# A change to a kernel

A Trainium2 kernel in raw Bass. Each change is traced through the code before it is run; then its result is given, and at the end why.

## The inputs

From the reference program:

~~~python
kernel_name = 'mk_xattn_seq_d2_seqx_r4_65af5c'
~~~

The reference program's inputs, by name, type and shape:

~~~text
x: float32 [4, 1024, 256]
ctx_1024: float32 [4, 154, 256]
L0_xattn_Wq1: float32 [256, 256]
L0_xattn_Wkv1: float32 [256, 512]
L0_xattn_Wo1: float32 [256, 256]
L0_xattn_bo1: float32 [256]
L0_xattn_Wq2: float32 [256, 256]
L0_xattn_Wkv2: float32 [256, 512]
L0_xattn_Wo2: float32 [256, 256]
L0_xattn_bo2: float32 [256]
L0_xattn_Wff1: float32 [256, 2048]
L0_xattn_bff1: float32 [2048]
L0_xattn_Wff2: float32 [1024, 256]
L0_xattn_bff2: float32 [256]
L0_xattn_ln1_s: float32 [256]
L0_xattn_ln1_b: float32 [256]
L0_xattn_ln2_s: float32 [256]
L0_xattn_ln2_b: float32 [256]
L0_xattn_ln3_s: float32 [256]
L0_xattn_ln3_b: float32 [256]
L1_xattn_Wq: float32 [256, 256]
L1_xattn_bq: float32 [256]
L1_xattn_Wk: float32 [256, 256]
L1_xattn_bk: float32 [256]
L1_xattn_Wv: float32 [256, 256]
L1_xattn_bv: float32 [256]
~~~

## The kernel

This version passes the check below. Parts that the changes do not touch are left out, as marked.

~~~python
from contextlib import ExitStack
import concourse.bass as bass
from concourse import mybir
F32 = mybir.dt.float32
BF16 = mybir.dt.bfloat16
ALU = mybir.AluOpType
ACT = mybir.ActivationFunctionType
AX_X = mybir.AxisListType.X
P = 128
B, S, D = 4, 1024, 256
H, DH = 16, 16
KD = D // P
CTX = 154
CT = CTX // 2
NCT = B * 2
CH = 256
TT = CH // P
NCH = B * S // CH
G = 4
W = P // G
NG = B * H // G
QH, QW = 2, 512
KT = S // P
STEPS = QH * KT
SLOTS = 2 * STEPS
NQ = S // P
PAIRS = G * NQ
FF = 4 * D
FM = FF // P
EPS = 1e-5
SCALE = 64 ** -0.5
GELU_A = 1.702
PART_AT = ((0, 1, 2), (2, 1, 0))
STACK = ((0, 1, 0), (1, 2, 2))
ROWS = 6 * DH
# ... lines 36 to 43 stand in the diff
    return (n < NCH,) + tuple(0 <= n - lag < NCH for lag in (MAX_LAG, ATT_LAG, MID_LAG, CROSS_LAG, LAST_LAG))
ON = 1
SEGMENTS = [(0, 4), (4, 6), (6, 8), (8, 10), (10, 12), (12, 16), (16, 20), (20, 22), (22, 24), (24, 26), (26, 27)]
def share(total, slot, at):
    if slot < at[0] or total == 0:
        return 0
    return 1 + min(total - 1, max(0, -(-(total - 1) * (slot + 1 - at[1]) // (at[2] - at[1]))))
def max_tiles(at):
    return min(2 * PAIRS, max(0, -(-2 * PAIRS * (at + 1 - SUB * MAX_FROM) // (SUB * MAX_OVER))))
def xattn_kernel(nc, t, out):
    ctx = ExitStack()
    with ctx:
        def sb(name, shape, dt=F32):
            return ctx.enter_context(nc.sbuf_tensor(name, shape, dt))
        def ps(name, shape):
            return ctx.enter_context(nc.psum_tensor(name, shape, F32))
        def sem(name):
            return ctx.enter_context(nc.semaphore(name))
        parts_s = nc.dram_tensor("parts_s", (2, B * P * 3, KD, S), BF16).ap()
        v_s = nc.dram_tensor("v_s", (B * S, H * W), F32).ap()
        o1_s = nc.dram_tensor("o1_s", (B * H * W, S), F32).ap()
        q2_s = nc.dram_tensor("q2_s", (NCH * P * 3, KD, CH), BF16).ap()
        o2_s = nc.dram_tensor("o2_s", (NCH * H * W, CH), F32).ap()
        k2_s = nc.dram_tensor("k2_s", (P * 3, B, KD * CTX), BF16).ap()
        v2_s = nc.dram_tensor("v2_s", (B * CTX, H * W), F32).ap()
        kp_s = nc.dram_tensor("kp_s", (D, B * CTX), F32).ap()
        vp_s = nc.dram_tensor("vp_s", (B * CTX, D), F32).ap()
# ... lines 71 to 91 left out
        qst_full = [sb(f"qst{u}", [P, G, S], BF16) for u in range(2)]
        qst = [q[0:ROWS + SHIFT, :, :] for q in qst_full]
        kst = [sb(f"kst{u}", [ROWS + SHIFT, G, S], BF16) for u in range(2)]
        vg = [sb(f"vg{u}", [P, KT, G * W]) for u in range(2)]
# ... lines 96 to 109 left out
        v_sb = sb("v_sb", [P, TT, H, W])
        x0 = sb("x0", [P, TT, D])
        x1 = [sb(f"x1_{u}", [P, TT, D]) for u in range(2)]
        oT = sb("oT", [P, KD, CH])
        den = sb("den", [P, KD, CH])
        x2 = sb("x2", [P, TT, D])
        xb = sb("xb", [P, TT, D])
        oT2 = sb("oT2", [P, KD, CH])
        den2 = sb("den2", [P, KD, CH])
        st, mv, ve, rs = [[sb(f"{name}{i}", shape) for i in range(2)] for name, shape in (
            ("st", [P, TT, 6]), ("mv", [P, TT, 2]), ("ve", [P, TT]), ("rs", [P, TT]))]
        q2_parts = sb("q2_parts", [P, 3, KD * CH], BF16)
        q2_f = sb("q2_f", [P, KD * CH])
        q2st_full = sb("q2st", [P, H, CH], BF16)
        q2st = q2st_full[0:ROWS + SHIFT, :, :]
        k2st = sb("k2st", [ROWS + SHIFT, H, CTX], BF16)
        v2 = sb("v2", [CT, 2, H * W])
        kpT = sb("kpT", [P, KD, CTX])
        vp = sb("vp", [CT, 2, D])
        mx2 = sb("mx2", [P, H, TT])
        sh2_hi = sb("sh2_hi", [H * TT, P], BF16)
        sh2_lo = sb("sh2_lo", [H * TT, P], BF16)
        probs2_full = sb("probs2", [P, 8, 2 * CH])
        probs2 = probs2_full[0:CT, :, :]
        o2_sb = sb("o2_sb", [P, 2, 2 * CH])
        th = sb("th", [P, 2, CH])
        gb = sb("gb", [P, 2, CH])
        hT = sb("hT", [P, FM, CH])
        mx3 = sb("mx3", [P, TT])
# ... lines 139 to 144 stand in the diff
            "p (i d) -> p i d", i=TT) for x in (oT, den, oT2)]
        v2_all = probs[0:CT, :, :, :].rearrange("p a g q -> p (a g q)").rearrange("p (c n) -> p c n", c=NCT)
        vp_all = probs2[0:CT, 0:4, :].rearrange("p a q -> p (a q)").rearrange("p (c n) -> p c n", c=NCT)
        ctx_n = probs2[0:CT, 4:8, :].rearrange("p a q -> p (a q)").rearrange("p (c n) -> p c n", c=NCT)
        cols_n = den[0:2 * FM + 8 * KD, 0, 0:P]
        wkv2 = hT[:, 0:4, :].rearrange("p a q -> p (a q)").rearrange("p (k n) -> p k n", k=KD)
        wl_n = [x[:, :, :] for x in (x0, xb, x2)]
        ctxT = [hT[:, 4:8, :].rearrange("p a q -> p (a q)")[:, 0:B * CTX],
                q2_parts[:, :, :].rearrange("p t n -> p (t n)").bitcast(F32)[:, 0:B * CTX]]
        kp_all = probs2_full[:, 4:8, :].rearrange("p a q -> p (a q)")[:, 0:KD * B * CTX].rearrange(
            "p (k n) -> p k n", k=KD)
        k2_part = [q2st_full[:, :, :].rearrange("p h s -> p (h s)")[:, i * KD * B * CTX:(i + 1) * KD * B * CTX].rearrange(
            "p (b k n) -> p b k n", b=B, k=KD) for i in range(3)]
        k2_rest = o_sb[:, :, 0:B * CTX // 2].rearrange("p f (b n) -> p f b n", n=CTX)
        ps_max = [ps(f"ps_max{i}", [P, 512]) for i in range(2)]
        ps_s = [ps(f"ps_s{i}", [P, 512]) for i in range(2)]
        ps_o = ps("ps_o", [P, 512])
        ps_last = ps("ps_last", [P, 512])
# ... lines 163 to 194 left out
        def loop_sem(name):
            loop_sems.append(sem(name))
            return loop_sems[-1]
# ... lines 198 to 206 left out
        a_f = [loop_sem("pre_q_copied"), loop_sem("pre_k_copied")]
        a_hi = [loop_sem("pre_q_hi"), loop_sem("pre_k_hi")]
        a_rest = [loop_sem("pre_q_rest"), loop_sem("pre_k_rest")]
        a_mid = [loop_sem("pre_q_mid"), loop_sem("pre_k_mid")]
        a_lo = [loop_sem("pre_q_lo"), loop_sem("pre_k_lo")]
        a_v = loop_sem("pre_v")
        a_vc = loop_sem("pre_v_copied")
        a_qkst = loop_sem("pre_parts_stored")
        a_vst = loop_sem("pre_v_stored")
        g_stack = loop_sem("att_stacks_loaded")
        g_mt = loop_sem("att_max_tile")
        g_mx = loop_sem("att_max")
        g_mp = loop_sem("att_max_of_pairs")
        g_mT = loop_sem("att_max_turned")
        g_shi = loop_sem("att_shift_hi")
        g_slo = loop_sem("att_shift_lo")
        g_shl = loop_sem("att_shift_loaded")
        g_s = loop_sem("att_scores")
        g_e = loop_sem("att_exp")
        g_av = loop_sem("att_pv")
        g_o = loop_sem("att_o_copied")
        g_ost = [loop_sem(f"att_o_stored{i}") for i in range(QH)]
# ... lines 229 to 235 stand in the diff
        c_st = [loop_sem(f"post_stats{i}") for i in range(2)]
        c_mv = [loop_sem(f"post_mean_var{i}") for i in range(2)]
        c_ve = [loop_sem(f"post_var_eps{i}") for i in range(2)]
        c_rs = [loop_sem(f"post_rstd{i}") for i in range(2)]
        c_xn = [loop_sem(f"post_normalised{i}") for i in range(2)]
        c_T = [loop_sem(f"post_turned{i}") for i in range(3)]
        c_y = [loop_sem(f"post_y{i}") for i in range(3)]
        c_q2 = loop_sem("post_q2")
        c_q2f = loop_sem("mid_q2_copied")
        c_q2hi = loop_sem("post_q2_hi")
        c_q2rest = loop_sem("post_q2_rest")
        c_q2mid = loop_sem("post_q2_mid")
        c_q2lo = loop_sem("post_q2_lo")
        c_q2st = loop_sem("post_q2_stored")
        c_q2stack = loop_sem("post_q2_stack_loaded")
        c_mt = loop_sem("post_max_tile")
        c_mx = loop_sem("post_max")
        c_mT = loop_sem("post_max_turned")
# ... lines 254 to 260 left out
        c_ost = loop_sem("post_o_stored")
        c_o2 = loop_sem("last_in_loaded")
# ... lines 263 to 268 left out
        c_qp = loop_sem("post_qp")
# ... lines 270 to 278 left out
        c_out = loop_sem("post_out")
        c_outst = loop_sem("post_out_stored")
        Q2F = 6
        def q2_heads(f):
            h0 = 3 * (f % Q2F)
            return f // Q2F, h0, min(3, H - h0)
        def within(v, hi):
            return v if isinstance(v, int) else nc.s_assert_within(
                v, 0, hi, skip_runtime_bounds_check_because="the loops' bounds are fixed by the shapes")
        def run(eng, body, segments):
            for n0, n1 in segments:
                if n1 - n0 <= 2:
                    for n in range(n0, n1):
                        body(n, n % 2, stages(n), stages(n - 1)[2], stages(n + 1))
                    continue
                with eng.Fori(n0 // 2, n1 // 2) as pair:
                    for u in range(2):
                        body(pair * 2 + u, u, stages(n0 + u), stages(n0 + u - 1)[2], stages(n0 + u + 1))
        def walk(n, flags, pre, mid, cross, last, att_work, max_work, tail, loads=lambda slot: None):
# ... lines 298 to 304 stand in the diff
                    yield from pre(n)
                yield from work
            chains = [
                (last(n - LAST_LAG) if has_last else iter(()), LAST_STEPS * has_last, LAST_AT),
                (cross(n - CROSS_LAG) if has_cross else iter(()), CROSS_STEPS * has_cross, CROSS_AT),
                (pre_mid(), PRE_STEPS * has_pre + MID_STEPS * has_mid, PRE_AT),
            ]
            def advance(i, slot):
                work, total, at = chains[i]
                for _ in range(share(total, slot - 1, at), share(total, slot, at)):
                    next(work)
            for slot in range(SLOTS):
                if has_max:
                    max_work(SUB * slot)
                if has_att:
                    att_work(slot)
                if has_max:
                    max_work(SUB * slot + 1)
                advance(0, slot)
                if has_max:
                    max_work(SUB * slot + 2)
                advance(1, slot)
                advance(2, slot)
                loads(slot)
            tail()
            assert all(next(work, None) is None for work, _, _ in chains)
        block = ctx.enter_context(nc.Block())
        @block.sync
        def _(sp):
# ... lines 334 to 343 left out
            at = 0
            for name in VECTORS:
                rows = t[name].shape[0] // P
                sp.dma_start(cols_n[at:at + rows, :], t[name].rearrange("(k p) -> k p", p=P)).then_inc(s_load, 16)
                at += rows
            for dst, name in ((wq1, "Wq1"), (wkv1, "Wkv1")):
                sp.dma_start(dst[:, :, :], wt(t["L0_xattn_" + name])).then_inc(s_load, 16)
# ... lines 351 to 362 left out
            for dst, src in loads:
                sp.dma_start(dst, src).then_inc(s_load2, 16)
            def context():
# ... lines 366 to 372 left out
                sp.dma_start(kp_s.rearrange("(k p) n -> p k n", p=P), kp_all[:, :, :]).then_inc(s_store, 16)
# ... lines 374 to 378 left out
            def wait(of, count):
                sp.wait_ge(of, count)
                sp.sem_inc(p_sp, 1)
            def pre(p):
                for _ in range(4):
                    yield
                wait(a_T, ON + p + 1)
                load_x((p + 1) % NCH)
                for _ in range(3):
                    yield
                b, c = within(p // (S // CH), B - 1), p % (S // CH)
                for kind in range(2):
                    wait(a_lo[kind], ON + p + 1)
                    sp.dma_start(parts_s[kind].rearrange("(b p t) k (c s) -> b c p (t k) s", b=B, p=P, s=CH)[b, c],
                                 qk_parts[kind][:, :, :].rearrange("p t (k s) -> p (t k) s", k=KD)).then_inc(a_qkst, 16)
                wait(a_vc, ON + p + 1)
                sp.dma_start(v_s.rearrange("(c i p) n -> c p i n", i=TT, p=P)[p],
                             v_sb[:, :, :, :].rearrange("p i h w -> p i (h w)")).then_inc(a_vst, 16)
                yield
            def load_stacks(m, par):
                b, k, a = within(m // G, B - 1), (m % G) // 2, m % 2
                wait(a_qkst, ON + (b + 1) * (S // CH) * 32)
                wait(a_vst, ON + (b + 1) * (S // CH) * 16)
                later = not isinstance(m, int) or m >= 2
                if later:
                    wait(g_s, ON + (m - 1) * 64)
                for kind, stack in ((0, qst), (1, kst)):
                    sp.dma_start(stack[par][0:3 * DH, :, :], parts_s[kind].rearrange(
                        "(b a j x) k s -> b a k x j s", b=B, a=2, j=G)[b, a, k]).then_inc(g_stack, 16)
                    for i, part in enumerate(STACK[kind]):
                        sp.dma_start(stack[par][(3 + i) * DH:(4 + i) * DH, :, :], parts_s[kind].rearrange(
                            "(b a j d t) k s -> b a k t d j s", b=B, a=2, j=G, t=3)[b, a, k, part]
                                     ).then_inc(g_stack, 16)
                if later:
# ... lines 413 to 424 stand in the diff
                wait(c_x[0], ON + o)
                sp.dma_start(x0[:, :, :], t["x"].rearrange("b s d -> (b s) d").rearrange(
# ... lines 427 to 434 stand in the diff
                             q2_parts[:, :, :].rearrange("p t n -> p (t n)")).then_inc(c_q2st, 16)
                yield
            def load_cross(o):
                b = within(o // (S // CH), B - 1)
                wait(c_s, ON + o * H)
                wait(c_q2st, ON + (o + 1) * 16)
                q2, k2 = [x.rearrange("x (e k) s -> x e (k s)", k=KD) for x in (q2st, k2st[:, :, :])]
                sp.dma_start(q2[0:3 * DH, :, :], q2_s.rearrange("(o e x) k s -> o x e (k s)", o=NCH, e=H // KD)[o]
                             ).then_inc(c_q2stack, 16)
                sp.dma_start(k2[0:3 * DH, :, :], k2_s.rearrange("(e x) b n -> b x e n", e=H // KD)[b]
                             ).then_inc(c_kv, 16)
                for i in range(3):
                    rows = slice((3 + i) * DH, (4 + i) * DH)
                    sp.dma_start(q2[rows, :, :], q2_s.rearrange(
                        "(o e d t) k s -> o t d e (k s)", o=NCH, e=H // KD, t=3)[o, STACK[0][i]]
                                 ).then_inc(c_q2stack, 16)
                    sp.dma_start(k2[rows, :, :], k2_s.rearrange(
                        "(e d t) b n -> b t d e n", e=H // KD, t=3)[b, STACK[1][i]]).then_inc(c_kv, 16)
                wait(c_av, ON + o * 4)
                sp.dma_start(v2[:, :, :], v2_s.rearrange("(b a p) n -> b p a n", b=B, p=CT)[b]).then_inc(c_kv, 16)
            def cross(o):
                for _ in range(14):
                    yield
                wait(c_slo, ON + o + 1)
                for row_, part in ((ROWS, sh2_hi), (ROWS + 1, sh2_lo)):
                    sp.dma_start(q2st[row_:row_ + 1, :, :].rearrange("a h (i p) -> a (h i) p", i=TT),
                                 part[:, :]).then_inc(c_shl, 16)
                for _ in range(11):
                    yield
                store_o2(o, 0)
                for _ in range(10):
                    yield
                store_o2(o, 1)
                yield
            def store_o2(o, e):
# ... lines 470 to 482 stand in the diff
            def last(o):
                for _ in range(LAST_STEPS - 1):
                    yield
                wait(c_out, ON + (o + 1) * 2)
                sp.dma_start(out.rearrange("b s d -> (b s) d").rearrange(
                    "(c i p) d -> c p i d", i=TT, p=P)[o], xb[:, :, :]).then_inc(c_outst, 16)
                yield
            def body(n, u, flags, att_before, after):
                has_max, has_att = flags[1:3]
                grp, m = n - ATT_LAG, n - MAX_LAG
                def store_o(group, qh):
                    wait(g_o, ON + group * QH + qh + 1)
                    sp.dma_start(o1_s.rearrange("(m p) (q s) -> m q p s", p=P, q=QH)[group, qh],
                                 o_sb[:, qh, :]).then_inc(g_ost[qh], 16)
                if has_max:
                    load_stacks(m, u)
                if att_before:
                    store_o(grp - 1, 1)
                def max_work(at):
                    if at == SUB * MAX_TURN:
                        wait(g_slo, ON + m + 1)
                        for row_, part in ((ROWS, sh_hi), (ROWS + 1, sh_lo)):
                            sp.dma_start(qst[u][row_:row_ + 1, :, :].rearrange("a j (q p) -> a (j q) p", p=P),
                                         part[:, :]).then_inc(g_shl, 16)
                def att_work(slot):
                    if slot == SLOTS // 2 + 2:
                        store_o(grp, 0)
# ... lines 510 to 519 stand in the diff
            run(sp, body, SEGMENTS[1:])
            sp.wait_ge(c_outst, ON + NCH * 16)
        @block.gpsimd
        def _(pool):
            nc.gpsimd.memset(ident[:, :], 0.0).then_inc(s_const, 1)
            pool.wait_ge(s_const, 1)
            nc.gpsimd.affine_select(out=ident[:, :], in_=ident[:, :], compare_op=ALU.not_equal, fill=1.0, base=0,
                                    pattern=[[-1, P]], channel_multiplier=1).then_inc(s_const, 1)
            nc.gpsimd.memset(neghalf[:, :], -0.5).then_inc(s_const, 1)
            v = v_sb[:, :, :, :]
            nc.gpsimd.memset(v, 0.0).then_inc(s_const, 1)
            pool.wait_ge(s_const, 4)
            nc.gpsimd.memset(v[:, :, :, DH:DH + 1], 1.0).then_inc(s_const, 1)
            def context():
                nc.gpsimd.memset(v2_all, 0.0).then_inc(s_zero, 1)
                pool.wait_ge(s_zero, 1)
                nc.gpsimd.memset(v2_all.rearrange("p c (h w) -> p (c h) w", w=W)[:, :, DH:DH + 1], 1.0).then_inc(s_zero, 1)
                pool.wait_ge(s_cols, 1)
                nc.gpsimd.tensor_scalar(b_tanh[:, :], bff1[:, FM:2 * FM], GELU_A / 2, 0.0, ALU.mult, ALU.add).then_inc(s_bias, 1)
                nc.gpsimd.tensor_scalar(b_half[:, :], bff1[:, FM:2 * FM], 0.5, 0.0, ALU.mult, ALU.add).then_inc(s_bias, 1)
                for f in range(4):
                    k, bs = f // 2, slice((f % 2) * B // 2, (f % 2 + 1) * B // 2)
# ... lines 542 to 546 left out
            def rstd(mean_var, var_eps, rstd_, ready, eps_done, done, count):
# ... lines 548 to 551 left out
                nc.gpsimd.tensor_tensor(rstd_[:, :], var_eps[:, :], neghalf[:, :], ALU.pow).then_inc(done, 1)
            def parts(x, part, at, copied, hi_ready, rest_ready, mid_ready, lo_ready, count):
                hi, mid, lo = [part[:, i, :] for i in at]
# ... lines 555 to 557 left out
                pool.wait_ge(rest_ready, ON + count)
                pool.sem_inc(p_pool, 1)
                nc.gpsimd.tensor_copy(mid, x[:, :]).then_inc(mid_ready, 1)
                pool.wait_ge(mid_ready, ON + count)
                nc.gpsimd.tensor_tensor(lo, x[:, :], mid, ALU.subtract).then_inc(lo_ready, 1)
            def pre(p):
                yield
                rstd(pre_mv, pre_ve, pre_rs, a_mv, a_ve, a_rs, p + 1)
                for _ in range(3):
                    yield
                pool.wait_ge(a_qkst, ON + p * 32)
                for i in range(2):
                    parts(qk_f[i], qk_parts[i], PART_AT[i], a_f[i], a_hi[i], a_rest[i], a_mid[i], a_lo[i], p + 1)
                    yield
                for _ in range(2):
                    yield
            def add_bias(dst, x, bias, done):
                for i in range(TT):
                    last = nc.gpsimd.tensor_tensor(dst[:, i, :], x[:, i, :], bias[:, :], ALU.add)
                last.then_inc(done, 1)
            def mid(o, has_pre):
                yield
                pool.wait_ge(c_in, ON + (o + 1) * 80)
                add_bias(x0, x0, bo1, c_xb[0])
                for _ in range(3):
                    yield
                rstd(mv[0], ve[0], rs[0], c_mv[0], c_ve[0], c_rs[0], o + 1)
                for _ in range(3):
                    yield
                pool.wait_ge(c_q2st, ON + o * 16)
                parts(q2_f, q2_parts, PART_AT[0], c_q2f, c_q2hi, c_q2rest, c_q2mid, c_q2lo, o + 1)
                yield
                yield
            def cross(o):
                for _ in range(CROSS_STEPS):
                    yield
            def last_by(u):
                def last(o):
                    pool.wait_ge(c_outst, ON + o * 16)
                    add_bias(xb, x1[u], bo2, c_xb[1])
                    for _ in range(4):
                        yield
                    rstd(mv[1], ve[1], rs[1], c_mv[1], c_ve[1], c_rs[1], o + 1)
                    yield
                    pool.wait_ge(c_x[1], ON + o + 1)
                    add_bias(xb, x2, bff2, c_xb[2])
                    for _ in range(LAST_STEPS - 5):
                        yield
                return last
            def body(n, u, flags, att_before, after):
                walk(n, flags, pre, mid, cross, last_by(1 - u), lambda slot: None, lambda at: None, lambda: None)
# ... lines 609 to 612 left out
        def _(act):
# ... lines 614 to 617 left out
            def context():
# ... lines 619 to 626 left out
                half = B * CTX // 2
                for f in range(4):
                    k, span = f // 2, slice((f % 2) * half, (f % 2 + 1) * half)
                    bs = slice((f % 2) * B // 2, (f % 2 + 1) * B // 2)
# ... lines 631 to 637 left out
                for c in range(NCT):
                    act.wait_ge(s_v2, c + 1)
                    nc.scalar.copy(v2_all[:, c, :].rearrange("p (h w) -> p h w", w=W)[:, :, 0:DH],
                                   ps_w[c % 3][0:CT, 0:D].rearrange("p (h d) -> p h d", d=DH)).then_inc(s_v2c, 1)
                act.wait_ge(s_bias, 2)
            def affine(dst, src, layer, done):
                for k in range(KD):
                    nc.scalar.activation(dst[:, k, :], src[:, k * CH:(k + 1) * CH], ACT.Identity,
                                         scale=ln_s[:, layer, k:k + 1], bias=ln_b[:, layer, k:k + 1]).then_inc(done, 1)
            def pre(p):
                for _ in range(3):
# ... lines 649 to 661 left out
                nc.scalar.copy(v_sb[:, :, :, 0:DH].rearrange("p i h d -> p (i h) d"),
                               ps_pre[:, :].rearrange("p (n d) -> p n d", d=DH)).then_inc(a_vc, 1)
                yield
                yield
            def mid(o, has_pre):
                for _ in range(6):
                    yield
                act.wait_ge(c_T[0], ON + o + 1)
                affine(oT, ps_pre, 1, c_y[0])
# ... lines 671 to 678 left out
            def cross_by(spare):
                def cross(o):
                    for _ in range(16):
                        yield
                    for h in range(H):
                        act.wait_ge(c_s, ON + o * H + h + 1)
# ... lines 685 to 688 left out
                        if h % G == 0 and h or h == H - 1:
                            g = max(0, h - 1) // G
                            if g == 0:
                                act.wait_ge(c_ost, ON + o * 32)
# ... lines 693 to 697 left out
            def last_by(spare):
                def last(o):
                    for _ in range(6):
                        yield
                    act.wait_ge(c_T[1], ON + o + 1)
                    affine(den2, ps_last, 2, c_y[1])
# ... lines 704 to 713 left out
                    for _ in range(5):
                        yield
                    act.wait_ge(c_T[2], ON + o + 1)
                    nc.scalar.copy(den2[:, :, :].rearrange("p k s -> p (k s)"), ps_last[:, :]).then_inc(c_y[2], 1)
                    yield
                    act.wait_ge(c_qp, ON + o + 1)
                    for k in range(KD):
                        nc.scalar.activation(oT2[:, k, :], ps_last[:, k * CH:(k + 1) * CH], ACT.Identity,
# ... lines 722 to 735 left out
            def body(n, u, flags, att_before, after):
# ... lines 737 to 745 left out
                def att_work(slot):
                    c, pair = divmod(slot, 2)
                    exp_tile(c, 2 * pair)
                    exp_tile(c, 2 * pair + 1)
                    if slot == SLOTS // 2:
# ... lines 751 to 754 left out
                walk(n, flags, pre, mid, cross_by(not flags[2]), last_by(not flags[2]), att_work, lambda at: None, tail)
# ... lines 756 to 759 left out
        def _(dve):
            for tile in (kst[0], kst[1], k2st):
                nc.vector.memset(tile[ROWS:ROWS + SHIFT, :, :], 1.0).then_inc(s_ones, 1)
            def context():
                dve.wait_ge(s_load2, N_REST * 16)
                dve.wait_ge(s_cols, 1)
                half = B * CTX // 2
                for f in range(4):
                    k, bs = f // 2, slice((f % 2) * B // 2, (f % 2 + 1) * B // 2)
# ... lines 769 to 775 left out
                    nc.vector.tensor_tensor(vp_all[:, c, :], ps_w[c % 3][0:CT, D:2 * D], bvl[0:CT, :],
                                            ALU.add).then_inc(s_vpb, 1)
            def stats(x, stat, mean_var, stat_done, mv_done, base):
                for i in range(TT):
                    nc.vector.bn_stats(stat[:, i, :], x[:, i, :]).then_inc(stat_done, 1)
                dve.wait_ge(stat_done, ON + base + TT)
                dve.sem_inc(p_dve, 1)
                for i in range(TT):
                    nc.vector.bn_aggr(mean_var[:, i, :], stat[:, i, :]).then_inc(mv_done, 1)
            def normalise(dst, x, mean_var, rstd_, done):
                for i in range(TT):
                    nc.vector.tensor_scalar(dst[:, i, :], x[:, i, :], mean_var[:, i, 0:1], rstd_[:, i:i + 1],
                                            ALU.subtract, ALU.mult).then_inc(done, 1)
            def pre(p):
                yield
                dve.wait_ge(a_x, ON + (p + 1) * 16)
                stats(pre_x, pre_st, pre_mv, a_st, a_mv, p * 2)
                yield
                dve.wait_ge(a_rs, ON + p + 1)
# ... lines 795 to 811 stand in the diff
                                        x[:, :, :].rearrange("p i d -> p (i d)"), ALU.add).then_inc(c_x[which], 1)
                dve.wait_ge(c_x[which], ON + o + 1)
# ... lines 814 to 821 stand in the diff
                        dve.wait_ge(c_xb[1], ON + o - LAST_LAG + MID_LAG + 1)
                    residual(0, x1[u], ps_pre, x0, o)
                    stats(x1[u], st[0], mv[0], c_st[0], c_mv[0], o * 2)
                    yield
                    dve.wait_ge(c_rs[0], ON + o + 1)
                    normalise(den_rows, x1[u], mv[0], rs[0], c_xn[0])
                    for _ in range(4):
                        yield
                return mid
            def cross_by(spare):
                def cross(o):
                    yield
                    for f in range(2 * Q2F):
                        i, h0, nh = q2_heads(f)
                        dve.wait_ge(c_mt, ON + o * 2 * Q2F + f + 1)
                        nc.vector.tensor_reduce(mx2[:, h0:h0 + nh, i], cross_banks[spare][f % 2][:, 0:nh * CTX].rearrange(
                            "p (h n) -> p h n", h=nh), AX_X, ALU.max).then_inc(c_mx, 1)
                        yield
                    dve.wait_ge(c_mT, ON + o + 1)
                    negative(ps_cross[0:H * TT, 0:P], sh2_hi, sh2_lo, c_shi, c_slo, o + 1)
                    for _ in range(CROSS_STEPS - 13):
                        yield
# ... lines 844 to 852 stand in the diff
                    stats(x2, st[1], mv[1], c_st[1], c_mv[1], o * 2)
                    yield
                    dve.wait_ge(c_rs[1], ON + o + 1)
                    normalise(oT2_rows, x2, mv[1], rs[1], c_xn[1])
                    yield
                    yield
                    for m in range(FM):
                        dve.wait_ge(c_th, ON + o * FM + m + 1)
                        dve.wait_ge(c_gb, ON + o * FM + m + 1)
                        nc.vector.scalar_tensor_tensor(th[:, m % 2, :], th[:, m % 2, :], 1.0, gb[:, m % 2, :],
                                                       ALU.add, ALU.mult).then_inc(c_gt, 1)
                        dve.wait_ge(c_gt, ON + o * FM + m + 1)
                        nc.vector.scalar_tensor_tensor(hT[:, m, :], last_banks[spare][m % 2][:, 0:CH], bff1[:, m:m + 1],
                                                       th[:, m % 2, :], ALU.add, ALU.mult).then_inc(c_h, 1)
                        yield
                    for _ in range(4):
                        yield
                    dve.wait_ge(c_f2, ON + o + 1)
                    residual(2, x2, ps_last, xb, o)
# ... lines 872 to 878 left out
                    nc.vector.tensor_scalar(nm3[:, :], mx3[:, :], -1.0, None, ALU.mult).then_inc(c_nm3, 1)
                    yield
                    dve.wait_ge(c_e3, ON + (o + 1) * TT)
                    nc.vector.reciprocal(inv3[:, :], sum3[:, :]).then_inc(c_inv3, 1)
# ... lines 883 to 886 left out
                    for i in range(TT):
                        nc.vector.scalar_tensor_tensor(xb[:, i, :], ps_last[:, i * D:(i + 1) * D], inv3[:, i:i + 1],
                                                       x2[:, i, :], ALU.mult, ALU.add).then_inc(c_out, 1)
                    yield
                    yield
                return last
            def negative(src, hi, lo, hi_done, lo_done, count):
                nc.vector.tensor_scalar(hi[:, :], src, -1.0, None, ALU.mult).then_inc(hi_done, 1)
                dve.wait_ge(hi_done, ON + count)
                nc.vector.scalar_tensor_tensor(lo[:, :], src, -1.0, hi[:, :], ALU.mult, ALU.subtract).then_inc(lo_done, 1)
            def body(n, u, flags, att_before, after):
                m = n - MAX_LAG
                def max_work(at):
                    for i in range(max_tiles(at - 1), max_tiles(at)):
                        dve.wait_ge(g_mt, ON + m * 2 * PAIRS + i + 1)
                        nc.vector.tensor_reduce(mxh[:, i // 2, i % 2:i % 2 + 1], ps_max[i % 2][:, :], AX_X,
                                                ALU.max).then_inc(g_mx, 1)
                    if at == SUB * MAX_TURN - 1:
                        dve.wait_ge(g_mx, ON + (m + 1) * 2 * PAIRS)
                        nc.vector.tensor_reduce(mxq[:, :], mxh[:, :, :], AX_X, ALU.max).then_inc(g_mp, 1)
                    if at == SUB * MAX_TURN:
# ... lines 908 to 915 stand in the diff
        @block.tensor
        def _(pe):
            mm = nc.tensor.matmul
            pe.wait_ge(s_load, N_FIRST * 16)
            pe.wait_ge(s_const, 2)
            nc.tensor.transpose(ps_o[:, 0:2 * FM + 8 * KD], cols_n, ident[0:2 * FM + 8 * KD, 0:2 * FM + 8 * KD]
                                ).then_inc(s_colT, 1)
            pe.wait_ge(s_const, 5)
            def context():
                pe.wait_ge(s_load2, N_REST * 16)
                for c in range(NCT):
                    if c >= 3:
                        pe.wait_ge(s_ctT, c - 2)
                    for k in range(KD):
                        last = nc.tensor.transpose(ps_w[c % 3][:, k * P:k * P + CT], ctx_n[:, c, k * P:(k + 1) * P],
                                                   ident[0:CT, 0:CT])
                    last.then_inc(s_ct, 1)
                for w in range(3):
# ... lines 934 to 940 left out
                half = B * CTX // 2
# ... lines 942 to 986 left out
            def pre_by(has_mid):
                def pre(p):
                    for _ in range(3):
                        yield
                    pe.wait_ge(a_vc, ON + p)
                    if has_mid:
# ... lines 993 to 1007 left out
            def mid(o, has_pre):
                for _ in range(3):
# ... lines 1010 to 1013 left out
                pe.wait_ge(c_on[0], ON + o + 1)
                project_rows(ps_pre, oT, wo1).then_inc(c_wo[0], 1)
# ... lines 1016 to 1022 left out
                project(ps_pre, wq2, oT).then_inc(c_q2, 1)
                yield
                yield
            def cross_by(spare):
                def cross(o):
# ... lines 1028 to 1042 left out
                    nc.tensor.transpose(ps_cross[0:H * TT, 0:P], mx2[:, :, :].rearrange("p h i -> p (h i)"),
                                        ident[:, :]).then_inc(c_mT, 1)
                    for _ in range(3):
                        yield
                    for h in range(H):
# ... lines 1048 to 1051 left out
                        else:
                            pe.wait_ge(c_e, ON + o * H + h - spare)
                        at = h % (H // KD) * KD + h // (H // KD)
                        for a in range(2):
                            last = mm(cross_banks[spare][h % 2][0:CT, a * CH:(a + 1) * CH], k2st[:, at, a * CT:(a + 1) * CT],
                                      q2st[:, at, :], start=True, stop=True)
                        last.then_inc(c_s, 1)
                        yield
                        if h % G == 0 and h or h == H - 1:
                            g = max(0, h - 1) // G
                            pe.wait_ge(c_e, ON + o * H + h + 1)
                            if spare:
                                pe.wait_ge(c_o, ON + o * 4 + g)
                            for a in range(2):
                                for j in range(G):
                                    i = G * g + j
                                    last = mm(ps_cross[j * W:(j + 1) * W, 0:CH],
                                              v2[:, a, i * W:(i + 1) * W], probs2[:, i % 8, a * CH:(a + 1) * CH],
                                              start=(a == 0), stop=(a == 1), tile_position=(0, j * W))
# ... lines 1071 to 1073 left out
            def last_by(spare):
                def last(o):
                    for _ in range(3):
                        yield
                    pe.wait_ge(c_on[1], ON + o + 1)
                    pe.wait_ge(c_out, ON + o * 2)
                    project_rows(ps_last, oT2, wo2).then_inc(c_wo[1], 1)
# ... lines 1081 to 1087 left out
                    for m in range(FM):
                        if m > spare:
                            pe.wait_ge(c_h, ON + o * FM + m - spare)
                        for part in range(2):
                            for k in range(KD):
                                last = mm(last_banks[spare][m % 2][:, part * CH:(part + 1) * CH],
                                          wff1[:, k, (part * FM + m) * P:(part * FM + m + 1) * P], den2[:, k, :],
# ... lines 1095 to 1111 left out
                    project(ps_last, wlT[:, 0, :, :], den2).then_inc(c_qp, 1)
                    yield
                    pe.wait_ge(c_qpb, ON + (o + 1) * 2)
                    for i in range(TT):
                        for k in range(KD):
                            last = mm(ps_last[:, i * CH:i * CH + CTX], oT2[:, k, i * P:(i + 1) * P], kpT[:, k, :],
# ... lines 1118 to 1137 left out
            def body(n, u, flags, att_before, after):
                grp, m = n - ATT_LAG, n - MAX_LAG
                def max_work(at):
                    qs, ks = qst[u], kst[u]
                    for i in range(max_tiles(at - 1), max_tiles(at)):
# ... lines 1143 to 1149 left out
                    if at == SUB * MAX_TURN:
# ... lines 1151 to 1159 left out
                def values(c):
# ... lines 1161 to 1164 left out
                    for j in range(G):
                        last = mm(ps_o[j * W:(j + 1) * W, :], vg[1 - u][:, kt, j * W:(j + 1) * W],
                                  probs[:, c % 2, j, :], start=(kt == 0), stop=(kt == KT - 1),
                                  tile_position=(0, j * W))
                    last.then_inc(g_av, 1)
                def att_work(slot):
                    c, pair = divmod(slot, 2)
# ... lines 1172 to 1178 left out
                walk(n, flags, pre_by(flags[3]), mid, cross_by(not flags[2]), last_by(not flags[2]), att_work, max_work, tail)
# ... lines 1180 to 1182 left out
VECTORS = ["L0_xattn_bff1"] + [f"L0_xattn_ln{i + 1}_{c}" for c in "sb" for i in range(3)] + [
# ... lines 1184 to 1190 left out
def kernel(**inputs):
    import numpy as _np
    import concourse.bacc as _bacc
    from concourse import mybir as _mybir
    from concourse.bass_utils import run_bass_kernel_spmd as _run
# ... lines 1196 to 1202 left out
    out = nc.dram_tensor("out_dram", (B, S, D), _mybir.dt.from_np(_np.dtype("float32")), kind="ExternalOutput").ap()
# ... lines 1204 to 1206 left out
~~~

## The check

Each version is built for the chip and then run in the instruction-level simulator with its race detector on. The run must end, and the outputs must be finite and agree with the reference within bounds. A version can fail by a data race, a semaphore race, a deadlock, NaN or inf, wrong values, a read of memory that it has not written, or a refusal by the build. The simulator fills memory that was never written with NaN and refuses most reads of bytes that still belong to an earlier tile.

## Change 1, to the kernel above

~~~diff
--- before.py
+++ after.py
@@ -36,8 +36,8 @@
 SHIFT = 2
 MAX_LAG, ATT_LAG, MID_LAG, CROSS_LAG, LAST_LAG = 4, 5, 9, 10, 11
 PRE_STEPS, MID_STEPS, CROSS_STEPS, LAST_STEPS = 8, 9, 36, 27
-PRE_AT, CROSS_AT, LAST_AT = (1, 3, 24), (0, 0, 26), (1, 2, 32)
-CROSS_LOAD, LAST_LOAD = 27, 29
+PRE_AT, CROSS_AT, LAST_AT = (1, 3, 24), (0, 0, 24), (1, 1, 32)
+CROSS_LOAD, DEN_LOAD, DEN_INV, LAST_LOAD = 26, 25, 27, 29
 SUB = 3
 MAX_FROM, MAX_OVER, MAX_TURN = 4, 25, 29
 def stages(n):
@@ -139,6 +139,7 @@
         nm3 = sb("nm3", [P, TT])
         sum3 = sb("sum3", [P, TT])
         inv3 = sb("inv3", [P, TT])
+        den_c = [sb(f"den_c{i}", [P, H * CH // P]) for i in range(2)]
         p3 = th[:, :, 0:CTX]
         p3T = gb[0:CT, :, :]
         oT_rows, den_rows, oT2_rows = [x[:, :, :].rearrange("p k s -> p (k s)").rearrange(
@@ -229,7 +230,9 @@
         c_in = loop_sem("mid_in_loaded")
         c_kv = loop_sem("cross_ctx_loaded")
         c_xb = [loop_sem(f"post_x_bias{i}") for i in range(3)]
+        c_den = [loop_sem(f"post_den_loaded{i}") for i in range(2)]
         c_rd = [loop_sem(f"post_inv_den{i}") for i in range(2)]
+        c_inv = [loop_sem(f"post_inv_stored{i}") for i in range(2)]
         c_on = [loop_sem(f"post_o_normed{i}") for i in range(2)]
         c_wo = [loop_sem(f"post_wo{i}") for i in range(2)]
         c_x = [loop_sem(f"post_x{i + 1}") for i in range(3)]
@@ -298,7 +301,7 @@
             has_pre, has_max, has_att, has_mid, has_cross, has_last = flags
             def pre_mid():
                 work = mid(n - MID_LAG, has_pre) if has_mid else iter(())
-                if has_mid:
+                for _ in range(2 * has_mid):
                     next(work)
                     yield
                 if has_pre:
@@ -413,12 +416,23 @@
                     wait(g_av, ON + (m - 1) * STEPS)
                 src = v_s.rearrange("(b k p) (g n) -> b g p k n", b=B, p=P, g=H // G)
                 sp.dma_start(vg[par][:, :, :], src[b, m % G]).then_inc(g_stack, 16)
-            def load_o(dst, dst_den, src, done):
-                rows = src.rearrange("(k h w) s -> k h w s", k=KD, w=W)
+            def packed(which, rows):
+                return (rows.rearrange("(r w) (c s) -> r c w s", w=W, c=P // H)[:, :, DH, :],
+                        den_c[which][:, :])
+            def load_den(which, rows):
+                dram, tile = packed(which, rows)
+                sp.dma_start(tile, dram).then_inc(c_den[which], 16)
+            def store_inv(which, rows):
+                dram, tile = packed(which, rows)
+                sp.dma_start(dram, tile).then_inc(c_inv[which], 16)
+            def load_sums(dst, rows, done):
                 for k in range(KD):
-                    sp.dma_start(dst[:, k, :], rows[k, :, 0:DH, :]).then_inc(done, 16)
-                    sp.dma_start(dst_den[:, k, :], rows[k, :, DH:DH + 1, :].to_broadcast(
-                        [P // DH, DH, CH])).then_inc(done, 16)
+                    sp.dma_start(dst[:, k, :], rows.rearrange("(k h w) s -> k h w s", k=KD, w=W)[k, :, 0:DH, :]
+                                 ).then_inc(done, 16)
+            def load_inv(dst, rows, done):
+                for k in range(KD):
+                    sp.dma_start(dst[:, k, :], rows.rearrange("(k h w) s -> k h w s", k=KD, w=W)[
+                        k, :, DH:DH + 1, :].to_broadcast([P // DH, DH, CH])).then_inc(done, 16)
             def mid(o, has_pre):
                 b, c = within(o // (S // CH), B - 1), o % (S // CH)
                 wait(c_q2, ON + o)
@@ -427,8 +441,16 @@
                     "(c i p) d -> c p i d", i=TT, p=P)[o]).then_inc(c_in, 16)
                 for i in range(QH):
                     wait(g_ost[i], ON + (o // (S // CH) + 1) * (H // G) * 16)
-                load_o(oT, den, o1_s.rearrange("(b r) (c s) -> b c r s", b=B, s=CH)[b, c], c_in)
-                for _ in range(MID_STEPS - 1):
+                rows = o1_s.rearrange("(b r) (c s) -> b c r s", b=B, s=CH)[b, c]
+                load_den(0, rows)
+                load_sums(oT, rows, c_in)
+                yield
+                wait(c_rd[0], ON + o + 1)
+                store_inv(0, rows)
+                yield
+                wait(c_inv[0], ON + (o + 1) * 16)
+                load_inv(den, rows, c_in)
+                for _ in range(MID_STEPS - 3):
                     yield
                 wait(c_q2lo, ON + o + 1)
                 sp.dma_start(q2_s.rearrange("(o p t) k s -> o p (t k s)", p=P, t=3)[o],
@@ -470,13 +492,23 @@
                 wait(c_o, ON + o * 4 + 2 * e + 2)
                 sp.dma_start(o2_s.rearrange("(o e g p) s -> o e p g s", e=2, g=2, p=P)[o, e],
                              o2_sb[:, e, :].rearrange("p (g s) -> p g s", g=2)).then_inc(c_ost, 16)
+            def o2_rows(o):
+                return o2_s.rearrange("(o r) s -> o r s", o=NCH)[o]
+            def load_last_den(o):
+                wait(c_ost, ON + (o + 1) * 32)
+                load_den(1, o2_rows(o))
+            def store_last_inv(o):
+                wait(c_rd[1], ON + o + 1)
+                store_inv(1, o2_rows(o))
             def load_last(o):
-                b = within(o // (S // CH), B - 1)
                 wait(c_s3, ON + o)
-                wait(c_ost, ON + (o + 1) * 32)
-                load_o(oT2, den2, o2_s.rearrange("(o r) s -> o r s", o=NCH)[o], c_o2)
-                sp.dma_start(kpT[:, :, :], kp_s.rearrange("(k p) (b n) -> b p k n", p=P, b=B)[b]).then_inc(c_o2, 16)
-            def load_last_values(o):
+                load_sums(oT2, o2_rows(o), c_o2)
+                sp.dma_start(kpT[:, :, :], kp_s.rearrange("(k p) (b n) -> b p k n", p=P, b=B)[
+                    within(o // (S // CH), B - 1)]).then_inc(c_o2, 16)
+            def load_last_inv(o):
+                wait(c_qp, ON + o)
+                wait(c_inv[1], ON + (o + 1) * 16)
+                load_inv(den2, o2_rows(o), c_o2)
                 wait(c_av3, ON + o)
                 sp.dma_start(vp[:, :, :], vp_s.rearrange("(b a p) n -> b p a n", b=B, p=CT)[
                     within(o // (S // CH), B - 1)]).then_inc(c_o2, 16)
@@ -510,10 +542,11 @@
                 def loads(slot):
                     if after[4] and slot == CROSS_LOAD:
                         load_cross(n + 1 - CROSS_LAG)
-                    if after[5] and slot == LAST_LOAD:
-                        load_last(n + 1 - LAST_LAG)
-                    if after[5] and slot == SLOTS - 1:
-                        load_last_values(n + 1 - LAST_LAG)
+                    if after[5]:
+                        for at, step in ((DEN_LOAD, load_last_den), (DEN_INV, store_last_inv),
+                                         (LAST_LOAD, load_last), (SLOTS - 1, load_last_inv)):
+                            if slot == at:
+                                step(n + 1 - LAST_LAG)
                 walk(n, flags, pre, mid, cross, last, att_work, max_work, lambda: None, loads)
             run(sp, body, SEGMENTS[:1])
             context()
@@ -795,17 +828,13 @@
                 normalise(pre_x, pre_x, pre_mv, pre_rs, a_xn)
                 for _ in range(6):
                     yield
-            def norm_o(which, o, sums, dens):
-                flat = dens[:, :, :].rearrange("p k s -> p (k s)")
+            def invert(which, o):
+                dve.wait_ge(c_den[which], ON + (o + 1) * 16)
+                nc.vector.reciprocal(den_c[which][:, :], den_c[which][:, :]).then_inc(c_rd[which], 1)
+            def norm_o(which, sums, invs):
                 o_flat = sums[:, :, :].rearrange("p k s -> p (k s)")
-                quarter = KD * CH // 4
-                for q in range(4):
-                    nc.vector.reciprocal(flat[:, q * quarter:(q + 1) * quarter],
-                                         flat[:, q * quarter:(q + 1) * quarter]).then_inc(c_rd[which], 1)
-                    if q % 2:
-                        yield
-                dve.wait_ge(c_rd[which], ON + (o + 1) * 4)
-                nc.vector.tensor_tensor(o_flat, o_flat, flat, ALU.mult).then_inc(c_on[which], 1)
+                nc.vector.tensor_tensor(o_flat, o_flat, invs[:, :, :].rearrange("p k s -> p (k s)"),
+                                        ALU.mult).then_inc(c_on[which], 1)
             def residual(which, dst, bank, x, o):
                 dve.wait_ge(c_xb[which], ON + o + 1)
                 nc.vector.tensor_tensor(dst[:, :, :].rearrange("p i d -> p (i d)"), bank[:, :],
@@ -814,8 +843,11 @@
             def mid_by(u, has_last):
                 def mid(o, has_pre):
                     yield
+                    invert(0, o)
+                    yield
+                    yield
                     dve.wait_ge(c_in, ON + (o + 1) * 80)
-                    yield from norm_o(0, o, oT, den)
+                    norm_o(0, oT, den)
                     yield
                     dve.wait_ge(c_wo[0], ON + o + 1)
                     if has_last:
@@ -844,9 +876,10 @@
                 return cross
             def last_by(spare):
                 def last(o):
-                    yield
+                    for _ in range(3):
+                        yield
                     dve.wait_ge(c_o2, ON + (o + 1) * 96)
-                    yield from norm_o(1, o, oT2, den2)
+                    norm_o(1, oT2, den2)
                     yield
                     dve.wait_ge(c_wo[1], ON + o + 1)
                     residual(1, x2, ps_last, xb, o)
@@ -908,8 +941,11 @@
                         dve.wait_ge(g_mT, ON + m + 1)
                         dve.wait_ge(g_shl, ON + m * 32)
                         negative(ps_max[0][0:PAIRS, 0:P], sh_hi, sh_lo, g_shi, g_slo, m + 1)
+                def inverses(slot):
+                    if after[5] and slot == DEN_INV:
+                        invert(1, n + 1 - LAST_LAG)
                 walk(n, flags, pre, mid_by(1 - u, flags[5]), cross_by(not flags[2]), last_by(not flags[2]),
-                     lambda slot: None, max_work, lambda: None)
+                     lambda slot: None, max_work, lambda: None, inverses)
             run(dve, body, SEGMENTS[:1])
             context()
             run(dve, body, SEGMENTS[1:])
~~~

### Trace

1. Hunks in order.
   - Constants: `CROSS_AT` becomes (0, 0, 24), `LAST_AT` becomes (1, 1, 32), `CROSS_LOAD` becomes 26; `DEN_LOAD` 25 and `DEN_INV` 27 are new.
   - `den_c`: two SBUF tensors [128, 32] fp32.
   - Semaphores: `c_den`, `c_inv`, two each, through `loop_sem`.
   - `walk`/`pre_mid`: on every engine, two pieces of `mid` run before `pre`, not one.
   - Sync helpers: `load_o` is split into `load_den`, `store_inv`, `load_sums`, `load_inv`.
   - Sync `mid`: three stages over `o1_s`, `den_c[0]`, `oT`, `den`, `c_in`.
   - Sync last loads: the same stages over `o2_s`, `den_c[1]`, `oT2`, `den2`, `c_o2`.
   - Sync `loads`: four slots, 25, 27, 29, 31.
   - DVE: `invert` and a single multiply in `norm_o`; new piece layout of `mid` and `last`; `inverses` hook in slot 27.
   - GpSimd, ScalarE and TensorE code has no hunk, but their `mid` generators go through the changed `pre_mid`.

2. Shapes of `packed`. `rows` is 512 by 256 (H*W = 16*32, CH = 256). The rearrangement with w=32, c=8 and index 16 on w gives 16 x 8 x 32, which is 4096 elements. `den_c` is 128 x 32, also 4096. The old code already moved an 8 x 16 x 256 view into a 128 x 256 tile, so unequal ranks are accepted. The in-place reciprocal has fp32 SBUF in and out. The space growth is 256 bytes per partition; the total cannot be formed from the printed lines.

3. Does `store_inv` collide in DRAM with `load_sums`? The store writes row 16 of each 32-row head; `load_sums` reads rows 0 to 15. The elements are disjoint. `load_den` read row 16 earlier, and `wait(c_rd[0], ON + o + 1)` follows DVE's wait on `c_den`, so that read has completed. The later broadcast read follows `wait(c_inv[0], ON + (o + 1) * 16)`, the full count of the store. The Trainium skill's DMA page says only the completion semaphore orders dependent DMAs, and that is what is used.

4. Counts on `c_in` per o: x0 gives 16, `load_sums` 32, `load_inv` 32, total 80. This matches `(o + 1) * 80`. On `c_o2`: sums 32, `kpT` 16, inverses 32, `vp` 16, total 96, as awaited. `c_rd` now rises by 1 per o, and its waits use ON + o + 1.

5. Piece counts of `mid`. Sync: 1 + 1 + 6 + 1 = 9 yields. DVE: yield, invert and yield, yield, `norm_o` and yield, residual/stats and yield, then 4 yields, total 9. GpSimd, unchanged: 1 + 3 + 3 + 1 + 1 = 9. The final assertion on exhausted chains is not tripped by these.

6. Now the order across engines, with `for _ in range(2 * has_mid)`. Take n = 9: `has_mid` is true (o = 0) and `has_pre` is true (9 < 16). The order on each engine is mid piece 1, mid piece 2, all of `pre(9)`, mid pieces 3 to 9.
   - Sync piece 1 issues x0, `load_den` and `load_sums`. Piece 2 waits for `c_rd[0]` and stores the inverses. Then comes `pre(9)`. Piece 3 waits for `c_inv[0]` and issues `load_inv(den, rows, c_in)`.
   - DVE piece 1 is empty; piece 2 is `invert(0, 0)`, which needs only `c_den[0]`.
   - GpSimd piece 1 is the bare `yield`. Piece 2 is `pool.wait_ge(c_in, ON + (o + 1) * 80)` and `add_bias(x0, x0, bo1, c_xb[0])`.

7. Can GpSimd's piece 2 be satisfied before its own `pre(9)`? At o = 0 it waits for 81. `c_in` begins at 1; sync piece 1 raises it by 16 + 32 to 49. The remaining 32 come only from `load_inv` in sync piece 3, behind sync's `pre(9)`.

8. What does sync's `pre(9)` require? First `wait(a_T, ON + p + 1)`, then, after three more yields, `wait(a_lo[kind], ON + p + 1)`, which is 11. `a_lo` is incremented by `nc.gpsimd.tensor_tensor(lo, x[:, :], mid, ALU.subtract).then_inc(lo_ready, 1)` in GpSimd's `parts`, once per p for each kind. By n = 9 it has counted p = 0 to 8 and stands at 10. The eleventh value comes from GpSimd's `pre(9)`, which is behind the wait for 81. `rstd(pre_mv, pre_ve, pre_rs, a_mv, a_ve, a_rs, p + 1)` is in that same blocked `pre`, and DVE's `dve.wait_ge(a_rs, ON + p + 1)` stands before its normalisation of `pre_x`.

9. Could another path finish `c_in`? `c_in` is incremented only in sync's x0 load, `load_sums` and `load_inv` as called from `mid`. The other loads use other semaphores, among them `c_den`, `c_o2`, `c_kv` and `g_stack`. No later chunk can supply them, since sync's queue is in order and is itself stuck in `pre(9)`. The GpSimd queue is also strict FIFO, so its `pre(9)` cannot pass the wait. The cycle is GpSimd on `c_in` to sync `load_inv`, to sync on `a_lo`, to GpSimd. Before the change, all 80 came from sync piece 1, and GpSimd's wait stood after its `pre`, so there was no cycle.

10. Earlier trips, n = 0 to 8: `has_mid` is false, so `range(0)` leaves `pre` as it was. The slot moves affect cross and last work, which begin at n = 10 and n = 11, and their first loads, `load_cross` in slot 26 of n = 9 and `load_last_den` in slot 25 of n = 10. `PRE_AT` completes the chain before slot 24, so the blocked pieces stand ahead of both.

11. Remaining places, briefly. `load_last_den` in slot 25 waits for `c_ost` at (o + 1) * 32; cross work now finishes before slot 24, so both stores of that o are already issued by sync. DVE's `invert(1, ...)` and sync's `store_last_inv` both stand in slot 27; the first needs only the load from slot 25, and the second needs the first's increment of `c_rd[1]`. `load_last_inv` overwrites `den2` after `wait(c_qp, ON + o)`, which follows the `project(ps_last, wlT[:, 0, :, :], den2)` read. No second fault is visible there.

12. Weighing. The rewritten denominator path has matching shapes, counts and DMA waits. The shared `pre_mid` order, however, moved GpSimd's unchanged wait for 80 ahead of its `pre`, while the last 32 counts moved behind sync's `pre`. The cycle at n = 9 does not depend on timing, and nothing printed fails before it. The forecast is a hang.

Verdict before the run: it deadlocks (chance of passing: 3 in 100).

### Result

The version deadlocked.

~~~text
DeadlockException: Deadlock detected!
simulate(): machine quiescent with 45 timeline(s) still parked — deadlock:
  core 0 I-14060: parked on SemWait { wait: SyncWait { sync_type: semaphore, id: 152, ant_name: Some("att_max"), wait_mode: sem_ge_imm, wait_value: Some(330), wait_reg: None }, receive_overhead_ns: 29 }
  core 0 I-2494: parked on SemWait { wait: SyncWait { sync_type: semaphore, id: 164, ant_name: Some("mid_in_loaded"), wait_mode: sem_ge_imm, wait_value: Some(81), wait_reg: None }, receive_overhead_ns: 35 }
  core 0 I-4137: parked on SemWait { wait: SyncWait { sync_type: semaphore, id: 158, ant_name: Some("att_scores"), wait_mode: sem_ge_imm, wait_value: Some(274), wait_reg: None }, receive_overhead_ns: 4 }
[cut]
~~~

## Trying a fix

Steps 6 to 9 found this fault: the line parked on `mid_in_loaded` at 81 is GpSimd's piece 2 of `mid(0)`, ahead of its `pre(9)`. A repair must put that wait in piece 3, beside sync's `load_inv`, while keeping nine pieces.

~~~diff
--- before.py
+++ after.py
@@ -610,8 +610,9 @@
                 last.then_inc(done, 1)
             def mid(o, has_pre):
-                yield
+                for _ in range(2):
+                    yield
                 pool.wait_ge(c_in, ON + (o + 1) * 80)
                 add_bias(x0, x0, bo1, c_xb[0])
-                for _ in range(3):
+                for _ in range(2):
                     yield
                 rstd(mv[0], ve[0], rs[0], c_mv[0], c_ve[0], c_rs[0], o + 1)
~~~

GpSimd now runs its `pre` before waiting for 80, so sync gets `a_lo` and reaches `load_inv`. The yields still total 2 + 2 + 3 + 1 + 1 = 9, `rstd` stays in piece 5, and `c_xb[0]` comes before DVE's residual in piece 5. The remaining risk is a fault first reached after n = 9, in the new last-stage loads or the moved slots, or in a left-out TensorE or ScalarE line. The printed waits look complete, so passing is likely. Chance of passing: 86 in 100.

The patched version passed the check.

The run confirms that putting GpSimd's wait in piece 3 of `mid` removes the deadlock; the patched version was not run on a chip. The patch cures the cycle and keeps the whole change. It gives up adding the bias to `x0` before `pre`, and still waits for all 80 where `add_bias` needs only the x load's 16. Another place to mend is that load, with a semaphore of its own, so the try's "must put that wait in piece 3" is too strict. No other hunk was tested alone.

## Why change 1 failed

A wait can be met only if none of the increments that it counts stands behind something that the waiting queue does later. The order of pieces in the code gives the first half; the Trainium skill's page "Debugging Trainium Hangs" names unsatisfiable semaphore waits as a cause of hangs. Before the change, sync issued every load counted on `c_in` ahead of its `pre`. A chip would hang too; not run there.

The trace in hindsight. The forecast was right. Steps 7 and 8 decided it, and both hold. The message confirms the awaited value in step 7; it does not print the 49. Step 9 names `a_lo` as sync's link, but sync meets `wait(a_T, ON + p + 1)` earlier and likely parks there. The lines that raise `a_T` are left out; even with `a_T` met, `a_lo` would hold sync ahead of `load_inv`. The counts in steps 4, 5 and 10 recount correctly. The trace named no second fault. The patched version keeps the DRAM round trip and the moved load slots, so the doubts closed in steps 3 and 11 produced no failure in the simulator.

To carry over. When one load batch is split into stages or a shared interleaving of chains is changed, check every unchanged waiter on the batch's total count, engine by engine: the last increment must not stand behind work that needs something the waiter's queue does after the wait.
